# A change to a kernel

A Trainium2 kernel in raw Bass. Each change is traced through the code before it is run; then its result is given, and at the end why.

## The inputs

From the reference program:

~~~python
kernel_name = 'mk_pixart_resid_d1_seqx_r2_b1ee68'
~~~

The reference program's inputs, by name, type and shape:

~~~text
x: float32 [4, 1024, 512]
ctx_1024: float32 [4, 64, 512]
condB_tau: float32 [4]
fside_BxS2_0: float32 [4, 64]
L0_xcond_Wq: float32 [512, 512]
L0_xcond_bq: float32 [512]
L0_xcond_Wk: float32 [512, 512]
L0_xcond_bk: float32 [512]
L0_xcond_Wv: float32 [512, 512]
L0_xcond_bv: float32 [512]
L0_xcond_Wo: float32 [512, 512]
L0_xcond_bo: float32 [512]
L0_ffn_gate_w: float32 [8, 512]
L0_ffn_up_w: float32 [8, 512, 512]
L0_ffn_up_b: float32 [8, 512]
L0_ffn_down_w: float32 [8, 512, 512]
L0_ffn_down_b: float32 [8, 512]
L0_ffn_sh_up_w: float32 [512, 512]
L0_ffn_sh_up_b: float32 [512]
L0_ffn_sh_down_w: float32 [512, 512]
L0_ffn_sh_down_b: float32 [512]
~~~

## The kernel

This version passes the check below. Parts that the changes do not touch are left out, as marked.

~~~python
from contextlib import ExitStack
import numpy as np
import concourse.bass as bass
from concourse import mybir
F32 = mybir.dt.float32
F16 = mybir.dt.float16
BF16 = mybir.dt.bfloat16
I32 = mybir.dt.int32
ALU = mybir.AluOpType
ACT = mybir.ActivationFunctionType
AX = mybir.AxisListType
P = 128
B, S, D, H, SK = 4, 1024, 512, 16, 64
DK = D // H
KB = D // P
TOKENS = B * S
TILES = TOKENS // P
TB = S // P
PAIRS = H // 2
QUADS = H // 4
VW = 2 * DK + 2
E = 8
PLACES = E + 1
TOPK = 2
SB = 2 * P
SLOTS = (TOKENS * TOPK + E * (SB - 1)) // SB
WSCALE = 16.0
EPS = 1e-5
EARLY = 4
META = 24
ROW = D + META
XROW = 2 * D
RBUF = ROW + TOPK
RING, FRONT = 6, 8
FILLS = 13
FILL = SLOTS // FILLS
HI, LO = 0, 1
PRODUCTS = ((HI, HI), (HI, LO), (LO, HI))
def build_program(nc, x, ctxT, tau, delta, wqT, wkT, wvT, woT, bq, bk, bv, bo,
                  gateT, ffn_w, up_b, down_b, out):
    ctx = ExitStack()
    with ctx:
        def sb(name, shape, dt=F32):
            return ctx.enter_context(nc.sbuf_tensor(name, shape, dt))
        def sem(name):
            return ctx.enter_context(nc.semaphore(name))
        def s2(name):
            return [sem(f"{name}0"), sem(f"{name}1")]
        U32 = mybir.dt.uint32
        xrows = nc.dram_tensor("xrows", [TILES, P, XROW], F32).ap()
        sorted_rows = nc.dram_tensor("sorted_rows", [SLOTS * SB, ROW], F32).ap()
        sorted_16 = sorted_rows.bitcast(F16)
        PLACE_W = 4 * KB * D // 2
        ATT0 = EARLY * PLACE_W
        FFN0 = PLACES * PLACE_W
        ARENA = 52200
        arena = sb("arena", [P, ARENA])
        small = sb("small", [P, 780])
        cuts = {"small": 0}
        def cut(tensor, key, words, dt=F32):
            a = cuts[key]
            cuts[key] = a + words
            v = tensor[:, a:a + words]
            return v if dt == F32 else v.bitcast(dt)
        def keep(words, dt=F32):
            return cut(small, "small", words, dt)
        weights = arena[:, 0:FFN0].bitcast(F16).rearrange(
# ... lines 68 to 72 left out
        tau_k = keep(B)
        tau_q = keep(B)
        bq_t = keep(B * KB).rearrange("p (b k) -> p b k", b=B)
        bq_c = keep(KB)
        bk_c = keep(KB)
# ... lines 78 to 83 left out
        eps_c = keep(1)
        stat2 = keep(6)
        mv2 = keep(2)
        rstd2 = keep(1)
        rowmax = keep(2 * H).rearrange("p (i h) -> p i h", i=2)
        rden = keep(H)
        ones3 = keep(P // 2, BF16)[0:3, :]
        cuts["att"] = ATT0
        def att(words, dt=F32):
            return cut(arena, "att", words, dt)
        wq = att(KB * D, F16).rearrange("p (h k n) -> p h k n", h=2, k=KB)
        xhl = att(2 * D, F16).rearrange("p (i h n) -> p i h n", i=2, h=2)
        wstage = att(2 * D).rearrange("p (i n) -> p i n", i=2)
        x_first = arena[:, cuts["att"]:cuts["att"] + TB * D].rearrange("p (t n) -> p t n", t=TB)
        prob = att(2 * H * SK).rearrange("p (i n) -> p i n", i=2)
        phl = att(2 * H * SK, F16).rearrange("p (i h n) -> p i h n", i=2, h=2)
        assert TB * D <= 4 * H * SK
        vblk = att(B * PAIRS * VW, F16).rearrange("p (h b r n) -> p h b r n", h=2, b=B, r=PAIRS)
        bo_b = att(D)
        shb_b = att(D)
        delta3 = att(B * SK // 2, BF16)[0:3, :].rearrange("p (b n) -> p b n", b=B)
        zero_first = att(ROW)
        cuts["att"] = (PLACES - 2) * PLACE_W
        wo = att(KB * D, F16).rearrange("p (h k n) -> p h k n", h=2, k=KB)
        xres = att(2 * D).rearrange("p (i n) -> p i n", i=2)
        ohl = att(D, F16).rearrange("p (h n) -> p h n", h=2)
        oT = att(D, F16).rearrange("p (h k t) -> p h k t", h=2, k=KB)
        pT = att(H * SK, F16).rearrange("p (h r t) -> p h r t", h=2, r=PAIRS)
        xn2 = att(D)
        nT = att(D, F16).rearrange("p (h k t) -> p h k t", h=2, k=KB)
        xrow = att(2 * XROW).rearrange("p (i n) -> p i n", i=2)
        assert cuts["att"] <= FFN0, cuts["att"]
        cuts["att"] = FFN0
        kblk = att(B * QUADS * 4 * SK).rearrange("p (b g n) -> p b g n", b=B, g=QUADS)
        xT = att(2 * KB * S // 2, F16).rearrange("p (h k t) -> p h k t", h=2, k=KB)
        qT = att(2 * KB * 4 * P).rearrange("p (i k t) -> p i k t", i=2, k=KB)
        xin = att(2 * D).rearrange("p (i n) -> p i n", i=2)
        xn1 = att(2 * D).rearrange("p (i n) -> p i n", i=2)
        zero_second = att(ROW)
        zero_rows = (zero_first, zero_second)
        assert cuts["att"] <= ARENA, cuts["att"]
        cuts["pro"] = 0
        def pro(words, dt=F32):
            return cut(arena, "pro", words, dt)
        wk_f = pro(KB * D).rearrange("p (k n) -> p k n", k=KB)
        wv_f = pro(KB * D).rearrange("p (k n) -> p k n", k=KB)
        wq_f = pro(KB * D).rearrange("p (k n) -> p k n", k=KB)
        wo_f = pro(KB * D).rearrange("p (k n) -> p k n", k=KB)
        gate_f = pro(KB * E).rearrange("p (k e) -> p k e", k=KB)
        ctx_f = pro(KB * B * SK).rearrange("p (k b n) -> p k b n", k=KB, b=B)
        ctx_2 = pro(KB * B * 2 * SK).rearrange("p (k b d n) -> p k b d n", k=KB, b=B, d=2)
        v_f = pro(B * D).rearrange("p (b r n) -> p b r n", b=B, r=PAIRS)
        bv_b = pro(D)
        tau_b = pro(B)
        delta_f = pro(B * SK)
        delta_p = pro(B * SK // 2, BF16)
        delta_s = pro(B * SK)
        HALF = TB // 2
        FIRST = TB + 1
        stat0 = pro(FIRST * 6).rearrange("p (t c) -> p t c", t=FIRST)
        mv0 = pro(FIRST * 2).rearrange("p (t c) -> p t c", t=FIRST)
        root0 = pro(3 * FIRST).rearrange("p (c t) -> p c t", c=3)
        assert cuts["pro"] <= ATT0
        cuts["ffn"] = FFN0
        def ffn(words, dt=F32):
            return cut(arena, "ffn", words, dt)
# ... lines 150 to 166 left out
        def row_buf(n):
            return front_rows[:, n, :] if n < FRONT else ring_rows[:, (n - FRONT) % RING, :]
        def parts(row):
            return row[:, 0:D].bitcast(F16).rearrange("p (h n) -> p h n", h=2)
# ... lines 171 to 180 left out
        def rt(a=TILES, c=E, dt=F32):
            v = cut(arena, "rt", a * c // (2 if dt == F16 else 1), dt)
            return v.rearrange("p (a c) -> p a c", a=a) if c > 1 else v
        N_IOTA = SLOTS + TILES + E
# ... lines 185 to 188 left out
        before = rt(1, P, F16).rearrange("p a c -> p (a c)")
# ... lines 190 to 193 left out
        PAD_T, PAD_E = TILES // 2, E // 2
        sums = [rt(PAD_T + TILES), rt(PAD_T + TILES)]
        totals_pad = rt(PAD_T + TILES)
        top, second, w_first, w_second, total, found = (rt(c=1) for _ in range(6))
# ... lines 198 to 203 left out
        base = rt(E, 1)
# ... lines 205 to 207 left out
        psum = ctx.enter_context(nc.psum_tensor("psum", [P, 8, 512], F32))
# ... lines 209 to 231 left out
        ctx2_ready, k_mm, kblk_ready, v_mm, v_read = (
            sem("ctx2_ready"), sem("k_mm"), sem("kblk_ready"), sem("v_mm"), sem("v_read"))
        vblk_ready, pro_dve, w_scaled, w_hi_ready, w_split, tau_ready, delta_ready, cleared = (
            sem("vblk_ready"), sem("pro_dve"), sem("w_scaled"), sem("w_hi_ready"), sem("w_split"),
            sem("tau_ready"), sem("delta_ready"), sem("cleared"))
# ... lines 237 to 240 left out
        trash_zeroed, filled = sem("trash_zeroed"), sem("filled")
        xin_loaded = s2("xin_loaded")
        ln1_stats, ln1_mv, ln1_rstd, ln1_done = sem("ln1_stats"), sem("ln1_mv"), sem("ln1_rstd"), sem("ln1_done")
        ln1_guess, ln1_steps, ln2_guess, ln2_steps, ln1_log, ln2_log = (
            sem("ln1_guess"), sem("ln1_steps"), sem("ln2_guess"), sem("ln2_steps"), sem("ln1_log"), sem("ln2_log"))
        xhi_done, xlo_done, xturn_done, xT_ready = sem("xhi_done"), sem("xlo_done"), sem("xturn_done"), sem("xT_ready")
        q_mm, q_ready = sem("q_mm"), sem("q_ready")
        scores_done, max_done, sub_done, exp_done, plo_done = (
            sem("scores_done"), sem("max_done"), sem("sub_done"), sem("exp_done"), sem("plo_done"))
        pturn_done, pT_ready, att_done, rden_done, norm_done = (
            sem("pturn_done"), sem("pT_ready"), sem("att_done"), sem("rden_done"), sem("norm_done"))
        ohi_done, olo_done, oturn_done, oT_ready, proj_done = (
            sem("ohi_done"), sem("olo_done"), sem("oturn_done"), sem("oT_ready"), sem("proj_done"))
# ... lines 254 to 283 left out
        POOL_CHUNKS = 6
        PER_PLACE = 2 * KB
        LATE_CHUNKS = (PLACES - EARLY) * PER_PLACE
        CHUNK_TILES = ((0, 1), (2,), (3,), (4, 5), (6,), (7,))
        def chunks_of(n):
            group = n // len(CHUNK_TILES)
            if group >= PLACES - EARLY:
                return ()
            return tuple(group * PER_PLACE + j for j in CHUNK_TILES[n % len(CHUNK_TILES)])
        def late_weights(c, h):
            j = c % PER_PLACE
            return weights[:, EARLY + c // PER_PLACE, j // KB, h, j % KB, :]
        def late_source(c):
            j = c % PER_PLACE
            return ffn_w[EARLY + c // PER_PLACE, j // KB, (j % KB) * P:(j % KB + 1) * P, :]
        def early_weights(n, h):
            return weights[:, n // TB, (n % TB) // KB, h, n % KB, :]
        def early_source(n):
            return ffn_w[n // TB, (n % TB) // KB, (n % KB) * P:(n % KB + 1) * P, :]
        def wait_row(eng, n):
            if n < FRONT + RING:
                eng.wait_ge(pair_loaded[n // 2], 16)
            else:
                eng.wait_ge(ring_loaded[(n - FRONT) % RING], 16 * ((n - FRONT) // RING))
        def wait_scattered(eng, n):
            eng.wait_ge(ring_scattered[(n - FRONT) % RING], 32 * ((n - FRONT) // RING + 1))
        def wait_all_scattered(eng):
            eng.wait_ge(front_scattered, 32 * FRONT)
            for n in range(TILES - RING, TILES):
                wait_scattered(eng, n)
        def load_pair(eng, n):
            bufs = front_rows[:, n:n + 2, 0:D] if n < FRONT else ring_rows[:, n - FRONT:n - FRONT + 2, 0:D]
            eng.dma_start(bufs, xrows[n:n + 2, :, D:XROW].rearrange("t p n -> p t n")).then_inc(pair_loaded[n // 2], 16)
        def reload_row(eng, n):
            eng.dma_start(row_buf(n)[:, 0:D], xrows[n, :, D:XROW]).then_inc(ring_loaded[(n - FRONT) % RING], 16)
        def load_slot(sp, n):
            if n >= 2:
                sp.wait_ge(sup_done, 2 * (n - 2) + 2)
            sp.dma_start_transpose(sT[:, n % 2].rearrange("p h k t -> p (h k) t"),
                                   sorted_16[n * SB:(n + 1) * SB, 0:2 * D]).then_inc(sT_landed[n % 2], 16)
            if n >= NMETA:
                sp.wait_ge(added, 16 * (2 * (n - NMETA) + 2))
            sp.dma_start(slot_meta[:, n % NMETA, :, :],
                         sorted_rows[n * SB:(n + 1) * SB, D:ROW].rearrange("(u p) c -> p u c", u=2)
                         ).then_inc(meta_landed[n % NMETA], 16)
        def transposes(eng, dst, src_hi_lo, n):
            for h in range(2):
                for k in range(n):
                    last = eng.transpose(dst[:, h, k, :], src_hi_lo[:, h, k * P:(k + 1) * P], ident)
            return last
        def split_products(eng, dst, lhs, rhs):
            n = 0
            for k in range(KB):
                for a, c in PRODUCTS:
                    last = eng.matmul(dst, lhs(a, k), rhs(c, k), start=(n == 0), stop=(n == 3 * KB - 1))
                    n += 1
            return last
        def bcast_rows(ap, n):
            return ap.rearrange("(o n) -> o n", o=1).to_broadcast([n, ap.shape[0]])
        def place_of(eng, n):
            return eng.value_load(slot_place[0:1, n:n + 1], min_val=1, max_val=E)
        with nc.Block() as block:
# ... lines 346 to 426 left out
            def _(act):
                def guess(i, count, mv, root, mv_done, log_done, done):
                    act.wait_ge(mv_done, count)
                    y = root[:, i, 0:1]
                    act.activation(y, mv, ACT.Ln, bias=eps_c).then_inc(log_done, 1)
                    act.wait_ge(log_done, count)
                    act.activation(y, y, ACT.Exp, scale=-0.5).then_inc(done, 1)
                def guess_1(i, count):
                    guess(i, count, mv1[:, i, 1:2], root1, ln1_mv, ln1_log, ln1_guess)
                def guess_2(count):
                    guess(0, count, mv2[:, 1:2], root2, ln2_mv, ln2_log, ln2_guess)
                act.preload_act_table_set("natural_log_exp_and_others")
                act.dma_start(tau_b, bcast_rows(tau, P)).then_inc(tau_loaded, 16)
                act.dma_start(delta_f[0:3, :], bcast_rows(delta, 3)).then_inc(tau_loaded, 16)
                act.dma_start(bq_c, bq).then_inc(tau_loaded, 16)
                act.dma_start(bk_c, bk).then_inc(tau_loaded, 16)
                act.dma_start(upb, up_b).then_inc(small_loaded, 16)
                act.dma_start(gate_f, gateT.rearrange("(k p) e -> p k e", p=P)).then_inc(small_loaded, 16)
# ... lines 445 to 451 left out
                def first_guess_of(g, a, z):
                    act.wait_ge(first_mv, z)
                    act.activation(root0[:, 0, a:z], mv0[:, a:z, 1], ACT.Ln, bias=eps_c).then_inc(first_log, 1)
                    act.wait_ge(first_log, g + 1)
                    act.activation(root0[:, 0, a:z], root0[:, 0, a:z], ACT.Exp, scale=-0.5).then_inc(first_guess, 1)
                def x_hi(m):
                    act.wait_ge(ln1_done, m + 1)
                    if m >= 2:
                        act.wait_ge(xturn_done, m - 1)
                    src = x_first[:, m, :] if m < TB else xn1[:, m % 2, :]
                    act.activation(xhl[:, m % 2, HI, :], src, ACT.Copy).then_inc(xhi_done, 1)
                def x_turned(m, q_count=None):
                    act.wait_ge(xturn_done, m + 1)
                    if q_count is not None:
                        act.wait_ge(q_mm, q_count)
                    c = m % TB
                    act.activation(xT[:, :, :, c * P:(c + 1) * P], turn16_ps, ACT.Copy).then_inc(xT_ready, 1)
                def q_out(q, s_count=None, src=proj_ps):
                    act.wait_ge(q_mm, q + 1)
                    if s_count is not None:
                        act.wait_ge(scores_done, s_count)
                    b = q // KB // 2
                    act.activation(qT[:, (q // KB) % 2, q % KB, :], src, ACT.Identity,
                                   bias=bq_t[:, b, q % KB:q % KB + 1], scale=tau_q[:, b:b + 1]).then_inc(q_ready, 1)
                def exps(m):
                    act.wait_ge(sub_done, m + 1)
                    act.activation(phl[:, m % 2, HI, :], prob[:, m % 2, :], ACT.Exp)
                    act.activation(prob[:, m % 2, :], prob[:, m % 2, :], ACT.Exp).then_inc(exp_done, 1)
                def k_out(g):
                    act.wait_ge(k_mm, g + 1)
                    for j in range(4):
                        r = slice(j * DK, (j + 1) * DK)
                        ins = act.activation(kblk[r, :, g, j * SK:(j + 1) * SK],
                                             psum[r, g % 2, 0:B * SK].rearrange("p (b n) -> p b n", b=B),
                                             ACT.Identity, bias=bk_c[r, g:g + 1])
                    ins.then_inc(kblk_ready, 1)
                act.wait_ge(tau_loaded, 64)
                act.wait_ge(cleared, 2)
                k_out(0)
                k_out(1)
                first_guess_of(0, 0, HALF)
                k_out(2)
# ... lines 494 to 496 left out
                act.wait_ge(small_loaded, 80)
                act.activation(gate[:, HI], gate_f, ACT.Copy, scale=WSCALE).then_inc(w_hi_ready, 1)
                x_turned(0)
                x_hi(2)
                act.wait_ge(q_loaded, 16)
                act.activation(wq[:, HI], wq_f, ACT.Copy, scale=WSCALE).then_inc(w_hi_ready, 1)
                x_turned(1)
                x_hi(3)
# ... lines 505 to 508 left out
                x_hi(5)
                act.wait_ge(tau_ready, 1)
                for q in range(KB):
                    q_out(q, src=first_q_ps[q % 2])
# ... lines 513 to 518 left out
                act.activation(wo[:, HI], wo_f, ACT.Copy, scale=WSCALE)
                act.activation(wo_f, wo_f, ACT.Copy, scale=WSCALE).then_inc(w_scaled, 1)
                act.wait_ge(vblk_ready, B)
                act.wait_ge(kblk_ready, KB)
                act.wait_ge(w_split, 2)
                def n_hi(m):
                    act.wait_ge(ln2_done, m + 1)
                    act.activation(xrow[:, m % 2, D:].bitcast(F16)[:, 0:D], xn2, ACT.Copy).then_inc(nhi_done, 1)
                def n_turned(m):
                    act.wait_ge(nturn_done, m + 1)
                    act.activation(nT, turn16_ps, ACT.Copy).then_inc(nT_ready, 1)
                def gate_out(m):
                    act.wait_ge(gate_done, m + 1)
                    act.activation(logits[:, m, :], gate_ps, ACT.Copy, scale=1.0 / WSCALE).then_inc(logits_ready, 1)
                def row_turned(m):
                    act.wait_ge(turned, m + 1)
                    if m >= 2:
                        act.wait_ge(up_done, m - 1)
                    act.activation(eT[:, m % 2], eturn16_ps[m % 2], ACT.Copy).then_inc(eT_ready, 1)
                def shared_silu(m):
                    act.wait_ge(up_done, m + 1)
                    if m >= 1:
                        act.wait_ge(hidden_split, m)
                    for k in range(KB):
                        cols = slice(k * P, (k + 1) * P)
                        ins = act.activation(hid[:, cols], up_ps[m % 2][:, cols], ACT.Silu,
                                             bias=upb[:, k:k + 1], scale=1.0 / WSCALE)
                    ins.then_inc(silu_done, 1)
# ... lines 547 to 609 left out
                def silu(n, place):
                    for a in range(2):
                        act.wait_ge(sup_done, 2 * n + a + 1)
                        if n >= 1:
                            act.wait_ge(shid_split, 2 * (n - 1) + a + 1)
                        for i in range(2):
                            m = 2 * a + i
                            ins = act.activation(shid[:, m, :], sup_ps[n % 2][:, a, i, :], ACT.Silu,
                                                 bias=upb[:, bass.ds(place * KB + m, 1)], scale=1.0 / WSCALE)
                        ins.then_inc(ssilu_done, 1)
# ... lines 620 to 637 left out
            def _(pool):
# ... lines 639 to 642 left out
                for u in range(2):
                    pool.iota(zero_rows[u][:, D:D + 1].bitcast(I32), pattern=[[0, 1]], base=TOKENS + u * P,
                              channel_multiplier=1).then_inc(consts_ready, 1)
                def x_lo(m):
                    pool.wait_ge(xhi_done, m + 1)
                    src = x_first[:, m, :] if m < TB else xn1[:, m % 2, :]
                    pool.tensor_tensor(xhl[:, m % 2, LO, :], src, xhl[:, m % 2, HI, :],
                                       ALU.subtract).then_inc(xlo_done, 1)
                def p_lo(m):
                    pool.wait_ge(exp_done, m + 1)
                    pool.tensor_tensor(phl[:, m % 2, LO, :], prob[:, m % 2, :], phl[:, m % 2, HI, :],
                                       ALU.subtract).then_inc(plo_done, 1)
                pool.memset(v_f, 0.0).then_inc(cleared, 1)
                pool.memset(kblk, 0.0).then_inc(cleared, 1)
                pool.wait_ge(cleared, 2)
                for m in range(FIRST):
                    x_lo(m)
                p_lo(0)
                pool.wait_ge(w_scaled, 1)
                pool.tensor_tensor(wo[:, LO], wo_f, wo[:, HI], ALU.subtract).then_inc(wo_split, 1)
                for n in range(TILES + 1):
                    if n < TILES:
                        pool.wait_ge(xres_loaded[n % 2], 16 * (n // 2 + 1))
                        pool.tensor_tensor(xres[:, n % 2, :], xres[:, n % 2, :], bo_b, ALU.add
                                           ).then_inc(xres_biased, 1)
                    if n + 1 < TILES:
                        p_lo(n + 1)
                    if n >= 1:
                        pool.wait_ge(nhi_done, n)
                        hl = xrow[:, (n - 1) % 2, D:].bitcast(F16)
                        pool.tensor_tensor(hl[:, D:], xn2, hl[:, 0:D], ALU.subtract).then_inc(nlo_done, 1)
                        x1 = xrow[:, (n - 1) % 2, 0:D]
                        pool.tensor_tensor(x1, x1, shb_b, ALU.add).then_inc(xrow_ready, 1)
                    if TB + n + 1 < TILES:
# ... lines 677 to 735 left out
            def _(dve):
                for u in range(2):
                    dve.memset(zero_rows[u][:, 0:D], 0.0).then_inc(consts_ready, 1)
                    dve.memset(zero_rows[u][:, D + 1:], 0.0).then_inc(consts_ready, 1)
                dve.memset(ones3, 1.0).then_inc(consts_ready, 1)
                dve.memset(eps_c, EPS).then_inc(consts_ready, 1)
                def newton(dst, count, var, root, i, guess_done, steps_done, done):
                    y, u = root[:, i, 0:1], root[:, i, 1:2]
                    dve.wait_ge(guess_done, count)
                    dve.tensor_scalar(u, var, EPS, y, ALU.add, ALU.mult).then_inc(steps_done, 1)
                    dve.wait_ge(steps_done, count * 2 - 1)
                    dve.tensor_scalar(u, u, y, -0.5, ALU.mult, ALU.mult).then_inc(steps_done, 1)
                    dve.wait_ge(steps_done, count * 2)
                    dve.tensor_scalar(dst, u, 1.5, y, ALU.add, ALU.mult).then_inc(done, 1)
                def max_sub(m, lo_count=None):
                    s3 = scores_ps.rearrange("p (h k) -> p h k", h=H)
                    dve.wait_ge(scores_done, m + 1)
                    dve.tensor_reduce(rowmax[:, m % 2, :], s3, AX.X, ALU.max).then_inc(max_done, 1)
                    dve.wait_ge(max_done, m + 1)
                    if lo_count is not None:
                        dve.wait_ge(plo_done, lo_count)
                    dve.tensor_tensor(prob[:, m % 2, :].rearrange("p (h k) -> p h k", h=H), s3,
                                      rowmax[:, m % 2, :].unsqueeze(2).to_broadcast([P, H, SK]),
                                      ALU.subtract).then_inc(sub_done, 1)
                def first_tile(m):
                    return x_first[:, m, :] if m < TB else xin[:, 0, :]
                pro_steps = 0
                def pro_step(instruction):
                    nonlocal pro_steps
                    pro_steps += 1
                    instruction.then_inc(pro_dve, 1)
                    dve.wait_ge(pro_dve, pro_steps)
                pro_step(dve.memset(vblk[:, :, :, :, 2 * DK:], 0.0))
                pro_step(dve.memset(vblk[0:SK, HI, :, :, 2 * DK], WSCALE))
                pro_step(dve.memset(vblk[SK:P, HI, :, :, 2 * DK + 1], WSCALE))
                dve.wait_ge(tau_loaded, 64)
                pro_step(dve.tensor_scalar(tau_k, tau_b, float(DK) ** -0.5, None, ALU.mult))
                pro_step(dve.tensor_scalar(tau_q, tau_k, 1.0 / WSCALE, None, ALU.mult))
                dve.tensor_tensor(bq_t, bq_c.unsqueeze(1).to_broadcast([P, B, KB]),
                                  tau_k.unsqueeze(2).to_broadcast([P, B, KB]), ALU.mult).then_inc(tau_ready, 1)
                dve.wait_ge(id_ready, 1)
                pro_step(dve.tensor_scalar(delta_f[0:3], delta_f[0:3], float(DK) ** -0.5, None, ALU.mult))
                for i in range(3):
                    pro_step(dve.tensor_copy(delta_p[0:3], delta_f[0:3]))
                    pro_step(dve.tensor_tensor(delta_f[0:3], delta_f[0:3], delta_p[0:3], ALU.subtract))
                    if i == 0:
                        pro_step(dve.tensor_scalar(delta_s[0:3], delta_p[0:3], ident[0:3, 0:1], None, ALU.mult))
                    else:
                        pro_step(dve.scalar_tensor_tensor(out=delta_s[0:3], in0=delta_p[0:3],
                                                          scalar=ident[0:3, i:i + 1], in1=delta_s[0:3],
                                                          op0=ALU.mult, op1=ALU.add))
                dve.tensor_copy(delta3.rearrange("p b n -> p (b n)"), delta_s[0:3]).then_inc(delta_ready, 1)
                dve.wait_ge(kv_loaded, 32)
                for d in range(2):
                    dve.tensor_copy(ctx_2[:, :, :, d, :], ctx_f).then_inc(ctx2_ready, 1)
                def first_moments(a, z):
                    for m in range(a, z):
                        dve.bn_stats(stat0[:, m, :], first_tile(m)).then_inc(first_stats, 1)
                    for m in range(a, z):
                        dve.wait_ge(first_stats, m + 1)
                        dve.bn_aggr(mv0[:, m, :], stat0[:, m, :]).then_inc(first_mv, 1)
                def first_norms(g, a, z):
                    dve.wait_ge(first_guess, g + 1)
                    guess, term, root = (root0[:, c, a:z] for c in range(3))
                    dve.scalar_tensor_tensor(out=term, in0=mv0[:, a:z, 1], scalar=EPS, in1=guess,
                                             op0=ALU.add, op1=ALU.mult).then_inc(first_steps, 1)
                    dve.wait_ge(first_steps, 3 * g + 1)
                    dve.tensor_tensor(term, term, guess, ALU.mult).then_inc(first_steps, 1)
                    dve.wait_ge(first_steps, 3 * g + 2)
                    dve.tensor_scalar(term, term, -0.5, 1.5, ALU.mult, ALU.add).then_inc(first_steps, 1)
                    dve.wait_ge(first_steps, 3 * g + 3)
                    dve.tensor_tensor(root, term, guess, ALU.mult).then_inc(first_rstd, 1)
                    dve.wait_ge(first_rstd, g + 1)
                    for m in range(a, z):
                        dst = x_first[:, m, :] if m < TB else xn1[:, 0, :]
                        dve.tensor_scalar(dst, first_tile(m), mv0[:, m, 0:1], root0[:, 2, m:m + 1],
                                          ALU.subtract, ALU.mult).then_inc(ln1_done, 1)
                def w_lo(dst, src, hi, n):
                    dve.wait_ge(w_hi_ready, n)
                    dve.scalar_tensor_tensor(out=dst, in0=src, scalar=WSCALE, in1=hi, op0=ALU.mult, op1=ALU.subtract
                                             ).then_inc(w_split, 1)
                def split_values(b):
                    dve.wait_ge(v_mm, b + 1)
                    for j in range(2):
                        r, c = slice(j * SK, (j + 1) * SK), slice(j * DK, (j + 1) * DK)
                        ins = dve.tensor_tensor(
                            v_f[r, b, :, c], value_ps[b][r, :].rearrange("p (r n) -> p r n", r=PAIRS)[:, :, c],
                            bv_b[r].rearrange("p (r n) -> p r n", r=PAIRS)[:, :, c], ALU.add)
                        if j == 1:
                            ins.then_inc(v_read, 1)
                    dve.wait_ge(v_read, b + 1)
                    hi, lo = vblk[:, HI, b, :, 0:2 * DK], vblk[:, LO, b, :, 0:2 * DK]
                    pro_step(dve.tensor_scalar(hi, v_f[:, b], WSCALE, None, ALU.mult))
                    dve.scalar_tensor_tensor(out=lo, in0=v_f[:, b], scalar=WSCALE, in1=hi,
                                             op0=ALU.mult, op1=ALU.subtract).then_inc(vblk_ready, 1)
                dve.wait_ge(first_loaded[0], 16)
                first_moments(0, HALF)
                first_norms(0, 0, HALF)
                dve.wait_ge(cleared, 2)
                dve.wait_ge(small_loaded, 80)
                split_values(0)
                w_lo(gate[:, LO], gate_f, gate[:, HI], 1)
                w_lo(wq[:, LO], wq_f, wq[:, HI], 2)
                dve.wait_ge(first_loaded[1], 16)
                dve.wait_ge(xin_loaded[0], 16)
                first_moments(HALF, FIRST)
                split_values(1)
# ... lines 843 to 860 left out
                def norm_heads(m):
                    dve.wait_ge(att_done, m + 1)
                    dve.reciprocal(rden.rearrange("p (r j) -> p r j", r=PAIRS),
                                   att_ps[:, :, 2 * DK:VW]).then_inc(rden_done, 1)
                    dve.wait_ge(rden_done, m + 1)
                    dve.tensor_tensor(att_o, att_o, rden.rearrange("p (r j) -> p r j", r=PAIRS).unsqueeze(3)
                                      .to_broadcast([P, PAIRS, 2, DK]), ALU.mult).then_inc(norm_done, 1)
                    dve.wait_ge(norm_done, m + 1)
                    dve.wait_ge(oturn_done, m)
# ... lines 870 to 873 left out
                def norm_rows(m):
                    newton(rstd2, m + 1, mv2[:, 1:2], root2, 0, ln2_guess, ln2_steps, ln2_rstd)
                    dve.wait_ge(ln2_rstd, m + 1)
                    if m >= 1:
                        dve.wait_ge(nlo_done, m)
                    dve.tensor_scalar(xn2, xrow[:, m % 2, 0:D], mv2[:, 0:1], rstd2, ALU.subtract, ALU.mult
                                      ).then_inc(ln2_done, 1)
# ... lines 881 to 908 left out
                def step(instruction):
                    nonlocal route_steps
                    route_steps += 1
                    instruction.then_inc(route_step, 1)
                    dve.wait_ge(route_step, route_steps)
                def over_experts(v):
                    return v.unsqueeze(2).to_broadcast([P, TILES, E])
# ... lines 916 to 929 left out
                def pick_second():
                    dve.tensor_reduce(second, masked, AX.X, ALU.max).then_inc(second_done, 1)
                    dve.wait_ge(second_done, 1)
                    step(dve.tensor_tensor(scratch8, masked, over_experts(second), ALU.is_equal))
                    step(dve.tensor_tensor(scratch8, scratch8, ranks, ALU.mult))
                    step(dve.tensor_reduce(found, scratch8, AX.X, ALU.max))
                    step(dve.tensor_tensor(second_hot, ranks, over_experts(found), ALU.is_equal))
                    dve.tensor_tensor(picks16, first_hot, second_hot, ALU.add).then_inc(picked, 1)
                def sum_tiles():
                    dve.wait_ge(consts2, 2)
                    dve.wait_ge(prefix_done, 1)
                    step(dve.tensor_copy(totals_pad[:, PAD_T:, :], totals_ps))
                    src = totals_pad
                    for k, shift in enumerate((1, 2, 4, 8, 16)):
                        dst = sums[k % 2]
                        step(dve.tensor_tensor(dst[:, PAD_T:, :], src[:, PAD_T:, :],
                                               src[:, PAD_T - shift:PAD_T + TILES - shift, :], ALU.add))
                        src = dst
                    return src
# ... lines 949 to 979 left out
                def place_pairs(up_to):
                    earlier = up_to[:, PAD_T - 1:PAD_T + TILES - 1, :]
                    step(dve.tensor_tensor(places_f, prefix_ps, earlier, ALU.add))
                    step(dve.tensor_tensor(places_f, places_f, base.unsqueeze(1).to_broadcast([P, TILES, E]), ALU.add))
                    for k, one_hot in enumerate((first_hot, second_hot)):
                        step(dve.tensor_tensor(scratch8, places_f, one_hot, ALU.mult))
                        step(dve.tensor_reduce(pos_f, scratch8, AX.X, ALU.add))
                        ins = dve.tensor_copy(meta[:, :, META + k].bitcast(I32), pos_f)
                        if k == 0:
                            step(ins)
                    ins.then_inc(routed, 1)
                def place_slots(end):
                    step(dve.tensor_tensor(slot_ge, slot_f.unsqueeze(2).to_broadcast([P, SLOTS, E]),
                                           end.unsqueeze(1).to_broadcast([P, SLOTS, E]), ALU.is_ge))
                    step(dve.tensor_reduce(slot_sum, slot_ge, AX.X, ALU.add))
                    dve.tensor_scalar(slot_place, slot_sum, 1.0, float(E), ALU.add, ALU.min).then_inc(slots_placed, 1)
                def split_hidden(m):
                    dve.wait_ge(silu_done, m + 1)
                    if m >= 2:
                        dve.wait_ge(down_done, m - 1)
                    dve.tensor_copy(hhl[:, m % 2, HI, :], hid).then_inc(hhi_done, 1)
                    dve.wait_ge(hhi_done, m + 1)
                    dve.tensor_tensor(hhl[:, m % 2, LO, :], hid, hhl[:, m % 2, HI, :], ALU.subtract
                                      ).then_inc(hidden_split, 1)
# ... lines 1004 to 1034 left out
                def split(n):
                    for a in range(2):
                        dve.wait_ge(ssilu_done, 2 * n + a + 1)
                        if n >= 2:
                            dve.wait_ge(sdown_done, 2 * (n - 2) + 2)
                        hid_a = shid[:, 2 * a:2 * a + 2, :]
                        hi, lo = (shl[:, n % 2, h, 2 * a:2 * a + 2, :] for h in (HI, LO))
                        dve.tensor_copy(hi, hid_a).then_inc(shi_done, 1)
                        dve.wait_ge(shi_done, 2 * n + a + 1)
                        dve.tensor_tensor(lo, hid_a, hi, ALU.subtract).then_inc(shid_split, 1)
                dve.wait_ge(down_done, TILES)
                for k in range(2):
# ... lines 1047 to 1062 left out
            def _(pe):
                def scores(m):
                    b, col, qi = m // TB, (m % 4) * P, (m // 4) % 2
                    for a in range(2):
                        bank = scores_ps[:, a * 512:(a + 1) * 512]
                        for j in range(2):
                            g = 2 * a + j
                            pe.matmul(bank[:, j * 256:(j + 1) * 256], qT[:, qi, g, col:col + P], kblk[:, b, g, :],
                                      start=(j == 0), stop=False, skip_group_check=True)
                        last = pe.matmul(bank, ones3, delta3[:, b:b + 1, :].to_broadcast([3, PAIRS, SK]),
                                         start=False, stop=True, skip_group_check=True)
                    last.then_inc(scores_done, 1)
                def x_turn(m):
                    pe.wait_ge(xlo_done, m + 1)
                    transposes(pe, turn16_ps, xhl[:, m % 2], KB).then_inc(xturn_done, 1)
                def project_q(q, dst=proj_ps):
                    half = (q // KB) % 2
                    split_products(pe, dst,
                                   lambda part, k: wq[:, part, k, (q % KB) * P:(q % KB + 1) * P],
                                   lambda part, k: xT[:, part, k, half * 512:(half + 1) * 512]).then_inc(q_mm, 1)
                pe.wait_ge(id_ready, 1)
                pe.wait_ge(consts_ready, 8)
                def keys(g):
                    if g >= 2:
                        pe.wait_ge(kblk_ready, g - 1)
                    for k in range(KB):
                        ins = pe.matmul(psum[:, g % 2, 0:B * SK], wk_f[:, k, g * P:(g + 1) * P],
                                        ctx_f[:, k].rearrange("p b n -> p (b n)"), start=(k == 0), stop=(k == KB - 1))
                    ins.then_inc(k_mm, 1)
                def values(b):
                    for k in range(KB):
                        ins = pe.matmul(value_ps[b], ctx_2[:, k, b].rearrange("p d n -> p (d n)"),
                                        wv_f[:, k, :], start=(k == 0), stop=(k == KB - 1))
                    ins.then_inc(v_mm, 1)
                pe.wait_ge(kv_loaded, 32)
                for g in range(QUADS):
                    keys(g)
                pe.wait_ge(v_loaded, 16)
                pe.wait_ge(ctx2_ready, 2)
                for b in range(B):
                    if b == 3:
                        pe.wait_ge(kblk_ready, QUADS)
                    values(b)
                    if b >= 1:
                        pe.wait_ge(xT_ready, b)
                    x_turn(b)
                pe.wait_ge(w_split, 2)
                for q in range(KB):
                    pe.wait_ge(xT_ready, KB + q)
                    if q >= 2:
                        pe.wait_ge(q_ready, q - 1)
                    project_q(q, first_q_ps[q % 2])
                    x_turn(KB + q)
                pe.wait_ge(q_ready, KB)
                pe.wait_ge(kblk_ready, QUADS)
                pe.wait_ge(delta_ready, 1)
                pe.wait_ge(v_read, B)
# ... lines 1120 to 1125 left out
                def next_scores(m):
                    if m < TILES:
                        pe.wait_ge(q_ready, 4 * (m // 4) + 4)
                        pe.wait_ge(sub_done, m)
                        scores(m)
                def n_turn(m):
                    pe.wait_ge(nlo_done, m + 1)
                    pe.wait_ge(oT_ready, min(m + 2, TILES))
                    hl = xrow[:, m % 2, D:].bitcast(F16).rearrange("p (h n) -> p h n", h=2)
                    transposes(pe, turn16_ps, hl, KB).then_inc(nturn_done, 1)
                def project_o(m):
                    if m == 0:
                        pe.wait_ge(wo_split, 1)
                    pe.wait_ge(oT_ready, m + 1)
                    pe.wait_ge(q_ready, min(m + KB + 2, TILES))
                    if m >= 1:
                        pe.wait_ge(x1_done, m)
                    split_products(pe, proj_ps, lambda part, k: oT[:, part, k, :],
                                   lambda part, k: wo[:, part, k, :]).then_inc(proj_done, 1)
                def gate_product(m):
                    pe.wait_ge(nT_ready, m + 1)
                    if m >= 1:
                        pe.wait_ge(logits_ready, m)
                    split_products(pe, gate_ps, lambda part, k: nT[:, part, k, :],
                                   lambda part, k: gate[:, part, k, :]).then_inc(gate_done, 1)
                def row_turn(m):
                    wait_row(pe, m)
                    if m >= 2:
                        pe.wait_ge(eT_ready, m - 1)
                    transposes(pe, eturn16_ps[m % 2], parts(row_buf(m)), KB).then_inc(turned, 1)
                def shared_up(m):
                    pe.wait_ge(eT_ready, m + 1)
                    if m >= 2:
                        pe.wait_ge(silu_done, m - 1)
                    for k in range(KB):
                        ins = split_products(pe, up_ps[m % 2][:, k * P:(k + 1) * P],
                                             lambda part, i: weights[:, 0, 0, part, i, k * P:(k + 1) * P],
                                             lambda part, i: eT[:, m % 2, part, i, :])
                    ins.then_inc(up_done, 1)
                def shared_down(m):
                    pe.wait_ge(hidden_split, m + 1)
                    if m >= 2:
                        pe.wait_ge(y_done, m - 1)
                    split_products(pe, down_ps[m % 2], lambda part, k: hhl[:, m % 2, part, k * P:(k + 1) * P],
                                   lambda part, k: weights[:, 0, 1, part, k, :]).then_inc(down_done, 1)
# ... lines 1171 to 1249 left out
                def down(n, place):
                    pe.wait_ge(shid_split, 2 * n + 2)
                    for u in range(2):
                        if n >= 1:
                            pe.wait_ge(sy_done, 2 * (n - 1) + u + 1)
                        split_products(pe, sdown_ps[u], lambda part, k: shl[:, n % 2, part, k, u * P:(u + 1) * P],
                                       lambda part, k: weights[:, bass.ds(place, 1), 1, part, k, :]
                                       .rearrange("p o n -> p (o n)")).then_inc(sdown_done, 1)
# ... lines 1258 to 1269 left out
INPUTS = ("x", "ctxT", "tau", "delta", "wqT", "wkT", "wvT", "woT", "bq", "bk", "bv", "bo",
# ... lines 1271 to 1277 left out
    def columns(bias):
        return t(bias.reshape(-1, P).T)
# ... lines 1280 to 1293 left out
def kernel(**inputs):
    import concourse.bacc as bacc
    from concourse.bass_utils import run_bass_kernel_spmd
    nc = bacc.Bacc("TRN2", target_bir_lowering=False, num_devices=1)
    arrays = {f"in_{k}": v for k, v in layout(inputs).items()}
    args = [nc.dram_tensor(f"in_{k}", arrays[f"in_{k}"].shape, F32, kind="ExternalInput").ap() for k in INPUTS]
    out = nc.dram_tensor("out", (TOKENS + 2 * P, D), F32, kind="ExternalOutput").ap()
    build_program(nc, *args, out)
    r = run_bass_kernel_spmd(nc, [arrays], core_ids=[0])
    return r.results[0]["out"][:TOKENS].reshape(B, S, D)
~~~

## The check

Each version is built for the chip and then run in the instruction-level simulator with its race detector on. The run must end, and the outputs must be finite and agree with the reference within bounds. A version can fail by a data race, a semaphore race, a deadlock, NaN or inf, wrong values, a read of memory that it has not written, or a refusal by the build. The simulator fills memory that was never written with NaN and refuses most reads of bytes that still belong to an earlier tile. The race detector takes semaphore waits and drains, with what follows from them, as order. Queue order serves between TensorE's matmuls and transposes, except in the row-tile case below; on another engine it does not order a compute instruction's write after an earlier compute instruction's read, whatever the distance. It also counts as data races, when nothing orders them, two engines on one PSUM bank and 32-partition quadrant, reads included; two matmuls from different row tiles of one tiling mode into one bank and quadrant; and two Pool instructions in which different Q7 cores both read or both write the same 16 partitions, the cores being counted from each operand's start partition. A wait on an engine's compute instruction covers its earlier compute instructions. Most reads of SBUF or PSUM bytes last written under another tensor's name are refused, padding included.

## Change 1, to the kernel above

~~~diff
--- before.py
+++ after.py
@@ -53,7 +53,7 @@
         PLACE_W = 4 * KB * D // 2
         ATT0 = EARLY * PLACE_W
         FFN0 = PLACES * PLACE_W
-        ARENA = 52200
+        ARENA = 52460
         arena = sb("arena", [P, ARENA])
         small = sb("small", [P, 780])
         cuts = {"small": 0}
@@ -87,7 +87,7 @@
         rstd2 = keep(1)
         rowmax = keep(2 * H).rearrange("p (i h) -> p i h", i=2)
         rden = keep(H)
-        ones3 = keep(P // 2, BF16)[0:3, :]
+        ones3 = keep(P // 2, F16)[0:3, :]
         cuts["att"] = ATT0
         def att(words, dt=F32):
             return cut(arena, "att", words, dt)
@@ -101,7 +101,7 @@
         vblk = att(B * PAIRS * VW, F16).rearrange("p (h b r n) -> p h b r n", h=2, b=B, r=PAIRS)
         bo_b = att(D)
         shb_b = att(D)
-        delta3 = att(B * SK // 2, BF16)[0:3, :].rearrange("p (b n) -> p b n", b=B)
+        delta3 = att(B * SK // 2, F16)[0:3, :].rearrange("p (b n) -> p b n", b=B)
         zero_first = att(ROW)
         cuts["att"] = (PLACES - 2) * PLACE_W
         wo = att(KB * D, F16).rearrange("p (h k n) -> p h k n", h=2, k=KB)
@@ -114,12 +114,13 @@
         xrow = att(2 * XROW).rearrange("p (i n) -> p i n", i=2)
         assert cuts["att"] <= FFN0, cuts["att"]
         cuts["att"] = FFN0
-        kblk = att(B * QUADS * 4 * SK).rearrange("p (b g n) -> p b g n", b=B, g=QUADS)
+        kblk = att(B * QUADS * 4 * SK, F16).rearrange("p (h b g n) -> p h b g n", h=2, b=B, g=QUADS)
         xT = att(2 * KB * S // 2, F16).rearrange("p (h k t) -> p h k t", h=2, k=KB)
-        qT = att(2 * KB * 4 * P).rearrange("p (i k t) -> p i k t", i=2, k=KB)
+        qT = att(2 * KB * 4 * P, F16).rearrange("p (h i k t) -> p h i k t", h=2, i=2, k=KB)
         xin = att(2 * D).rearrange("p (i n) -> p i n", i=2)
         xn1 = att(2 * D).rearrange("p (i n) -> p i n", i=2)
         zero_second = att(ROW)
+        q_f = att(4 * P)
         zero_rows = (zero_first, zero_second)
         assert cuts["att"] <= ARENA, cuts["att"]
         cuts["pro"] = 0
@@ -132,11 +133,12 @@
         gate_f = pro(KB * E).rearrange("p (k e) -> p k e", k=KB)
         ctx_f = pro(KB * B * SK).rearrange("p (k b n) -> p k b n", k=KB, b=B)
         ctx_2 = pro(KB * B * 2 * SK).rearrange("p (k b d n) -> p k b d n", k=KB, b=B, d=2)
+        k_f = pro(KB * B * SK).rearrange("p (k b n) -> p k b n", k=KB, b=B)
         v_f = pro(B * D).rearrange("p (b r n) -> p b r n", b=B, r=PAIRS)
         bv_b = pro(D)
         tau_b = pro(B)
         delta_f = pro(B * SK)
-        delta_p = pro(B * SK // 2, BF16)
+        delta_p = pro(B * SK // 2, F16)
         delta_s = pro(B * SK)
         HALF = TB // 2
         FIRST = TB + 1
@@ -244,7 +246,7 @@
         ln1_guess, ln1_steps, ln2_guess, ln2_steps, ln1_log, ln2_log = (
             sem("ln1_guess"), sem("ln1_steps"), sem("ln2_guess"), sem("ln2_steps"), sem("ln1_log"), sem("ln2_log"))
         xhi_done, xlo_done, xturn_done, xT_ready = sem("xhi_done"), sem("xlo_done"), sem("xturn_done"), sem("xT_ready")
-        q_mm, q_ready = sem("q_mm"), sem("q_ready")
+        q_mm, q_hi, q_ready, k_hi = sem("q_mm"), sem("q_hi"), sem("q_ready"), sem("k_hi")
         scores_done, max_done, sub_done, exp_done, plo_done = (
             sem("scores_done"), sem("max_done"), sem("sub_done"), sem("exp_done"), sem("plo_done"))
         pturn_done, pT_ready, att_done, rden_done, norm_done = (
@@ -470,21 +472,24 @@
                     act.wait_ge(q_mm, q + 1)
                     if s_count is not None:
                         act.wait_ge(scores_done, s_count)
-                    b = q // KB // 2
-                    act.activation(qT[:, (q // KB) % 2, q % KB, :], src, ACT.Identity,
-                                   bias=bq_t[:, b, q % KB:q % KB + 1], scale=tau_q[:, b:b + 1]).then_inc(q_ready, 1)
+                    b, dst = q // KB // 2, qT[:, HI, (q // KB) % 2, q % KB, :]
+                    act.activation(dst, src, ACT.Identity, bias=bq_t[:, b, q % KB:q % KB + 1], scale=tau_k[:, b:b + 1])
+                    act.wait_ge(q_ready, q)
+                    act.activation(q_f, src, ACT.Identity, bias=bq_t[:, b, q % KB:q % KB + 1], scale=tau_k[:, b:b + 1]
+                                   ).then_inc(q_hi, 1)
                 def exps(m):
                     act.wait_ge(sub_done, m + 1)
-                    act.activation(phl[:, m % 2, HI, :], prob[:, m % 2, :], ACT.Exp)
-                    act.activation(prob[:, m % 2, :], prob[:, m % 2, :], ACT.Exp).then_inc(exp_done, 1)
+                    act.activation(phl[:, m % 2, HI, :], prob[:, m % 2, :], ACT.Exp, scale=1.0 / WSCALE)
+                    act.activation(prob[:, m % 2, :], prob[:, m % 2, :], ACT.Exp, scale=1.0 / WSCALE).then_inc(exp_done, 1)
                 def k_out(g):
                     act.wait_ge(k_mm, g + 1)
                     for j in range(4):
                         r = slice(j * DK, (j + 1) * DK)
-                        ins = act.activation(kblk[r, :, g, j * SK:(j + 1) * SK],
-                                             psum[r, g % 2, 0:B * SK].rearrange("p (b n) -> p b n", b=B),
-                                             ACT.Identity, bias=bk_c[r, g:g + 1])
-                    ins.then_inc(kblk_ready, 1)
+                        act.activation(kblk[r, HI, :, g, j * SK:(j + 1) * SK],
+                                       psum[r, g % 2, 0:B * SK].rearrange("p (b n) -> p b n", b=B),
+                                       ACT.Identity, bias=bk_c[r, g:g + 1])
+                    act.activation(k_f[:, g], psum[:, g % 2, 0:B * SK].rearrange("p (b n) -> p b n", b=B),
+                                   ACT.Identity, bias=bk_c[:, g:g + 1]).then_inc(k_hi, 1)
                 act.wait_ge(tau_loaded, 64)
                 act.wait_ge(cleared, 2)
                 k_out(0)
@@ -655,8 +660,24 @@
                 pool.memset(v_f, 0.0).then_inc(cleared, 1)
                 pool.memset(kblk, 0.0).then_inc(cleared, 1)
                 pool.wait_ge(cleared, 2)
-                for m in range(FIRST):
+                def q_lo(q):
+                    pool.wait_ge(q_hi, q + 1)
+                    half, k = (q // KB) % 2, q % KB
+                    pool.tensor_tensor(qT[:, LO, half, k, :], q_f, qT[:, HI, half, k, :], ALU.subtract
+                                       ).then_inc(q_ready, 1)
+                for g in range(QUADS):
+                    pool.wait_ge(k_hi, g + 1)
+                    for j in range(4):
+                        r, c = slice(j * DK, (j + 1) * DK), slice(j * SK, (j + 1) * SK)
+                        ins = pool.tensor_tensor(kblk[r, LO, :, g, c], k_f[r, g], kblk[r, HI, :, g, c], ALU.subtract)
+                    ins.then_inc(kblk_ready, 1)
+                for m in range(6):
                     x_lo(m)
+                for q in range(KB):
+                    q_lo(q)
+                    if q < 3:
+                        x_lo(q + 6)
+                q_lo(KB)
                 p_lo(0)
                 pool.wait_ge(w_scaled, 1)
                 pool.tensor_tensor(wo[:, LO], wo_f, wo[:, HI], ALU.subtract).then_inc(wo_split, 1)
@@ -667,6 +688,8 @@
                                            ).then_inc(xres_biased, 1)
                     if n + 1 < TILES:
                         p_lo(n + 1)
+                    if n + KB + 1 < TILES:
+                        q_lo(n + KB + 1)
                     if n >= 1:
                         pool.wait_ge(nhi_done, n)
                         hl = xrow[:, (n - 1) % 2, D:].bitcast(F16)
@@ -770,11 +793,11 @@
                 pro_step(dve.memset(vblk[SK:P, HI, :, :, 2 * DK + 1], WSCALE))
                 dve.wait_ge(tau_loaded, 64)
                 pro_step(dve.tensor_scalar(tau_k, tau_b, float(DK) ** -0.5, None, ALU.mult))
-                pro_step(dve.tensor_scalar(tau_q, tau_k, 1.0 / WSCALE, None, ALU.mult))
+                pro_step(dve.tensor_scalar(tau_q, tau_k, WSCALE, None, ALU.mult))
                 dve.tensor_tensor(bq_t, bq_c.unsqueeze(1).to_broadcast([P, B, KB]),
-                                  tau_k.unsqueeze(2).to_broadcast([P, B, KB]), ALU.mult).then_inc(tau_ready, 1)
+                                  tau_q.unsqueeze(2).to_broadcast([P, B, KB]), ALU.mult).then_inc(tau_ready, 1)
                 dve.wait_ge(id_ready, 1)
-                pro_step(dve.tensor_scalar(delta_f[0:3], delta_f[0:3], float(DK) ** -0.5, None, ALU.mult))
+                pro_step(dve.tensor_scalar(delta_f[0:3], delta_f[0:3], WSCALE * float(DK) ** -0.5, None, ALU.mult))
                 for i in range(3):
                     pro_step(dve.tensor_copy(delta_p[0:3], delta_f[0:3]))
                     pro_step(dve.tensor_tensor(delta_f[0:3], delta_f[0:3], delta_p[0:3], ALU.subtract))
@@ -1067,8 +1090,10 @@
                         bank = scores_ps[:, a * 512:(a + 1) * 512]
                         for j in range(2):
                             g = 2 * a + j
-                            pe.matmul(bank[:, j * 256:(j + 1) * 256], qT[:, qi, g, col:col + P], kblk[:, b, g, :],
-                                      start=(j == 0), stop=False, skip_group_check=True)
+                            for k, (h, i) in enumerate(PRODUCTS):
+                                pe.matmul(bank[:, j * 256:(j + 1) * 256], qT[:, h, qi, g, col:col + P],
+                                          kblk[:, i, b, g, :], start=(j == 0 and k == 0), stop=False,
+                                          skip_group_check=True)
                         last = pe.matmul(bank, ones3, delta3[:, b:b + 1, :].to_broadcast([3, PAIRS, SK]),
                                          start=False, stop=True, skip_group_check=True)
                     last.then_inc(scores_done, 1)
@@ -1084,7 +1109,7 @@
                 pe.wait_ge(consts_ready, 8)
                 def keys(g):
                     if g >= 2:
-                        pe.wait_ge(kblk_ready, g - 1)
+                        pe.wait_ge(k_hi, g - 1)
                     for k in range(KB):
                         ins = pe.matmul(psum[:, g % 2, 0:B * SK], wk_f[:, k, g * P:(g + 1) * P],
                                         ctx_f[:, k].rearrange("p b n -> p (b n)"), start=(k == 0), stop=(k == KB - 1))
@@ -1101,7 +1126,7 @@
                 pe.wait_ge(ctx2_ready, 2)
                 for b in range(B):
                     if b == 3:
-                        pe.wait_ge(kblk_ready, QUADS)
+                        pe.wait_ge(k_hi, QUADS)
                     values(b)
                     if b >= 1:
                         pe.wait_ge(xT_ready, b)
@@ -1110,7 +1135,7 @@
                 for q in range(KB):
                     pe.wait_ge(xT_ready, KB + q)
                     if q >= 2:
-                        pe.wait_ge(q_ready, q - 1)
+                        pe.wait_ge(q_hi, q - 1)
                     project_q(q, first_q_ps[q % 2])
                     x_turn(KB + q)
                 pe.wait_ge(q_ready, KB)
@@ -1137,7 +1162,7 @@
                     if m == 0:
                         pe.wait_ge(wo_split, 1)
                     pe.wait_ge(oT_ready, m + 1)
-                    pe.wait_ge(q_ready, min(m + KB + 2, TILES))
+                    pe.wait_ge(q_hi, min(m + KB + 2, TILES))
                     if m >= 1:
                         pe.wait_ge(x1_done, m)
                     split_products(pe, proj_ps, lambda part, k: oT[:, part, k, :],
~~~

### Trace

1. Hunks in order.
- ARENA goes from 52200 to 52460 words. `ones3`, `delta3` and `delta_p` turn from BF16 to F16.
- `kblk` and `qT` become F16 hi/lo pairs. `q_f` (512 words, att) and `k_f` (1024 words, pro) are new.
- Semaphores `q_hi` and `k_hi` are new.
- `q_out` writes `qT[HI]` and `q_f` from PSUM. `exps` takes scale 1/16. `k_out` writes `kblk[HI]` and `k_f`.
- Pool gains `q_lo`, four rounds of four 32-partition subtractions, and a new order of `x_lo` and `q_lo`.
- DVE changes the factors of `tau_q`, `bq_t` and delta.
- PE runs three products per score group. Four PSUM-release waits move to `k_hi` or `q_hi`.

2. Space. `FFN0` = 9*4096 = 36864. Adding 4096 three times gives 49152; `xin` and `xn1` reach 51200, `zero_second` (536) 51736, and `q_f` 52248, under 52460. In pro: the four weights take 8192, then 8224, 9248, 11296, `k_f` 12320, `v_f` 14368, 14880, 14884, 15140, 15268, 15524, 15578, 15596, 15623, under ATT0 = 16384. The printed SBUF tensors take (52460 + 780)*4 = 212960 bytes. The Trainium skill's SBUF page gives about 208 KiB = 212992 usable. Rounding each to 32 bytes gives 209856 + 3136 = 212992, still not over. The printed tensors fit.

3. Shapes. `kblk` has 8192 halves = 2*4*4*256. `qT` has 8192 = 2*2*4*512. `k_f[r, g]` is [32, 4, 64], and so is `kblk[r, HI, :, g, c]`. Score operands are all F16, with 128 columns stationary and 256 moving. The groups in one bank start once, at `j == 0 and k == 0`; the second 256 columns find cleared bits and overwrite. Then `ones3` adds over 512 columns and the bits are set. This closes.

4. Is the scaling consistent? `wq` carries 16, so `src*tau_k` is 16 times the wanted q. The bias is `bq_c*tau_q` with `tau_q = 16*tau_k`. Delta carries 16 too. Scores and row maxima are 16 times larger, and `scale=1.0 / WSCALE` in both exponentials removes it. `tau_k` is written before `tau_ready`, which ACT awaits. Three F16 delta parts keep at least as many bits as three BF16 parts at ordinary sizes. No wrong values here.

5. `k_out` against PE. `keys(2)` waits `k_hi` 1, raised by the full-width read of bank 0. The four 32-partition reads precede it on ACT, and a wait on an engine's compute instruction covers its earlier compute instructions. `keys(3)` waits 2 for bank 1. `values(3)` waits 4. PSUM release closes.

6. Are the `k_f` bytes kept until Pool reads them? Words 11296 to 12320 lie under weight places 2 and 3. ACT passes `act.wait_ge(kblk_ready, KB)` after the `wo` casts, and `kblk_ready` is now raised by Pool once per g, after its reads. Four increments match KB = 4. The early weight writes themselves are left out. On the printed lines this closes.

7. `q_f` is a single buffer. `q_out(0)` waits `q_ready` 0; `q_out(1)` waits 1, after `q_lo(0)` has read it; `q_out(7)` waits 7; `q_out(15)` waits 15. The HI half is written before that wait, but slot q reuses slot q-8, whose reuse hangs on `s_count` scores. Those scores follow `q_ready` waits, hence `q_lo(q-8)`. The call sites giving `s_count` are left out. `q_lo` is called for 0 to 3, then 4, then n+5 for n = 0..26, ending at 31: thirty-two calls.

8. A cycle in the prologue? Pool `q_lo(0)` stands behind `x_lo(5)`, and ACT runs `x_hi(5)` before `q_out(0)`. PE `project_q(0)` needs `xT_ready` 4. `x_lo(6)` needs `x_hi(6)`, which needs `xturn_done` 5, from `x_turn(4)` after `project_q(0)`. `q_lo(1)` follows `x_lo(6)`; `q_out(2)` needs `q_ready` 2, satisfied by `q_lo(1)`. No cycle shows. Ahead of the main loop the order of `q_out(4)` and `exps(0)` is left out, so no deadlock can be claimed there.

9. Neighbours of the new Pool instructions. The loop runs `r = slice(j * DK, (j + 1) * DK)`, that is partitions 0-31, 32-63, 64-95 and 96-127. The check counts Q7 cores from each operand's start partition. At j=1 cores 0 and 1 therefore work on partitions 32-47 and 48-63; at j=2 on 64-79 and 80-95; at j=3 on 96-111 and 112-127. A full-width instruction has core 2 on 32-47, core 4 on 64-79 and core 6 on 96-111.

10. Does anything separate the loop from the earlier full-width instructions? `pool.memset(kblk, 0.0)` has core 2 write 32-47, but `pool.wait_ge(cleared, 2)` stands between. Inside the loop, j=1 of g=0 and j=1 of g=1 use the same cores on the same partitions, and different j touch different partitions. Both close.

11. What separates it from the instruction after? The loop ends with g=3, j=3 and `ins.then_inc(kblk_ready, 1)`. Next comes `x_lo(0)`: `pool.wait_ge(xhi_done, m + 1)` and a 128-partition `tensor_tensor` reading `x_first` and `xhl[HI]` and writing `xhl[LO]`. Pool itself never waits on `kblk_ready`. Could `xhi_done` 1 imply it? `x_hi(0)` waits `ln1_done` 1, from `first_norms(0, 0, HALF)`, which follows `first_guess`, `first_mv` and `first_loaded`. None of these depends on the Pool subtractions. ACT's printed wait for `kblk_ready` comes only after the `wo` casts, far behind `x_hi(0)`. PE now uses `k_hi` for `keys` and `values`, and its `kblk_ready` wait follows the first projections, so `xturn_done` brings no order either.

12. The GPSIMD page of the Trainium skill says that consecutive Pool instructions are no barrier between Q7 cores: a core starts its next share when its own is done. So core 0 may still read and write partitions 96-111 for g=3, j=3 while core 6 does so for `x_lo(0)`. The stated rule names both-read and both-write on the same 16 partitions by different cores, with no demand for the same bytes. This pair meets it. Lines 494 to 496 of ACT are left out; they could add an order only through a `kblk_ready` wait there, and nothing printed suggests one.

13. Later Pool instructions, `q_lo`, `p_lo` and the `wo` split, are full width from partition 0, so core k always meets partitions 16k to 16k+15. They add no further such pair among themselves.

14. Weighing. Space, shapes, scaling, PSUM release and semaphore counts hold on the printed lines. The one fault found is the unordered change from 32-partition Pool operands to 128-partition ones at `x_lo(0)`, in the prologue and ahead of any output. The forecast is a data race; the residual doubt is whether the detector asks for shared bytes, and what the left-out lines order.

Verdict before the run: it fails with a data race (chance of passing: 30 in 100).

### Result

The version was refused by the build.

~~~text
AssertionError: ran out of SBUF while allocating tensor small (dt.float32[128, 780]); need 3120B, have 2992B (base=226352, top=229344)
  line 1326, in kernel: build_program(nc, *args, out)
  line 58, in build_program: small = sb("small", [P, 780])
  line 44, in sb: return ctx.enter_context(nc.sbuf_tensor(name, shape, dt))
~~~

## Trying a fix

The build has 2992 bytes left for `small`, which needs 780*4 = 3120, so 128 are missing. `ARENA = 52460` makes the arena 209840 bytes; base 226352 minus that is 16512, so 16512 bytes precede it below top 229344. Step 2 counted 16384 reserved bytes and no more. Without any rounding, the arena may have at most 229344 - 16512 - 3120 = 209712 bytes, or 52428 words. The printed att cuts end at 52248, so the 212 words above `q_f` serve no printed tensor. Cutting ARENA to 52248 frees 848 bytes and keeps every new buffer. The build error also hides the pair of steps 11 and 12: 32-partition subtractions on Pool, then the full-width `x_lo(0)`. A repair must order it too; a wait on `kblk_ready` after the loop does so.

~~~diff
--- before.py
+++ after.py
@@ -54,5 +54,5 @@
         ATT0 = EARLY * PLACE_W
         FFN0 = PLACES * PLACE_W
-        ARENA = 52460
+        ARENA = 52248
         arena = sb("arena", [P, ARENA])
         small = sb("small", [P, 780])
@@ -672,4 +672,5 @@
                         ins = pool.tensor_tensor(kblk[r, LO, :, g, c], k_f[r, g], kblk[r, HI, :, g, c], ALU.subtract)
                     ins.then_inc(kblk_ready, 1)
+                pool.wait_ge(kblk_ready, QUADS)
                 for m in range(6):
                     x_lo(m)
~~~

The arena takes 208992 bytes, so `small` starts at 225504 and ends at 228624, 720 bytes below top. The att assertion holds with equality. Pool raises `kblk_ready` four times before its new wait, and those subtractions need only `k_hi`, so no cycle arises. Doubt remains about left-out lines: later tensors that share the bytes of `q_f` or `k_f`, further allocations, and the order of `q_out` and `exps` in the main loop. A pass is somewhat likelier than not. Chance of passing: 66 in 100.

The patched version passed the check.

The run confirms that the patched version builds and meets the check; it was not run on a chip. The `ARENA` hunk cures the shortage and gives up spare words. No run tested the wait alone, so "A repair must order it too" is unproven. It rules out any overlap of the cores' last subtractions with `x_lo(0)`.

## Why change 1 failed

Both SBUF tensors have to fit between the space reserved below them and the top that the builder reports. That limit comes from the build. Before the change, `ARENA = 52200` with `small` asked for 208800 + 3120 = 211920 bytes and left 912. The change adds 260 words, or 1040 bytes.

For the Pool pair, the check's rule on Q7 cores applies; a wait on the last subtraction's semaphore supplies the order.

On a chip. The build refuses this version, so no program exists and nothing reaches a chip.

The trace in hindsight. Step 2 went wrong. It added the right bytes, 209840 + 3120 = 212960, but compared them with "about 208 KiB" taken as exactly 212992. Its rounded sum came to 212992, a margin of zero against a figure the SBUF page marks with ≈, and it still concluded "The printed tensors fit." The real room is 212832, 160 bytes less. The exact limit appears only in the message, but the raw sum already left only 32 bytes below the assumed limit.

Steps 9 to 12 named a second fault, which the stated check covers. A race is likely, but it was not run: the build stopped first, and the patched version has the wait on `kblk_ready` before `x_lo(0)`. Step 14 repeated step 2's error by saying that space holds, and so it forecast this race without allowing for the build's earlier refusal.

To carry over. When a change enlarges an SBUF arena to within a few hundred bytes of the page's approximate 208 KiB, treat the fit as open: the builder here gave 160 bytes less than 212992. Compare the new size with the last cut as well.
